# A change to a kernel

A Trainium2 kernel in Tile for eight cores. Each change is traced through the code before it is run; then its result is given, and at the end why.

## The inputs

From the reference program:

~~~python
kernel_name = 'mk_adaln_d1_jaxref_r4_884b7f'
~~~

The reference program's inputs, by name, type and shape, before any split over the cores:

~~~text
L0_attn_x: bfloat16 [2, 1024, 512]
L0_attn_Wq: bfloat16 [512, 2048]
L0_attn_Wk: bfloat16 [512, 512]
L0_attn_Wv: bfloat16 [512, 512]
L0_attn_Wo: bfloat16 [2048, 512]
L0_ffn_w_gate_up: bfloat16 [4096, 512]
L0_ffn_w_proj: bfloat16 [512, 2048]
L0_c: bfloat16 [2, 512]
L0_wmod: bfloat16 [512, 3072]
~~~

## The kernel

This version passes the check below.

~~~python
import ml_dtypes
import numpy as np
import concourse.bass as bass
import concourse.tile as tile
from concourse import mybir
BF = mybir.dt.bfloat16
F32 = mybir.dt.float32
AF = mybir.ActivationFunctionType
ALU = mybir.AluOpType
AX = mybir.AxisListType
EIGHT = ("core_a", "core_b", "hbm")
GROUPS = [list(range(8))]
S = 1024
def input_shard_spec():
    return {
        "L0_attn_x": (None, EIGHT, None),
        "L0_attn_Wq": (None, EIGHT),
        "L0_attn_Wk": (None, EIGHT),
        "L0_attn_Wv": (None, EIGHT),
        "L0_ffn_w_gate_up": (EIGHT, None),
        "L0_ffn_w_proj": (None, EIGHT),
        "L0_wmod": (None, EIGHT),
    }
def _tables():
    half = 32
    inv = 1.0 / 10000.0 ** (np.arange(half, dtype=np.float32) / half)
    ang = np.arange(S, dtype=np.float32)[:, None] * inv[None, :].astype(np.float32)
    cos = np.cos(ang).T
    sin = np.sin(ang).T
    c = np.tile(cos, (4, 1))
    s = np.concatenate([-sin, sin, -sin, sin], axis=0)
    ident = np.eye(128, dtype=np.float32)
    perm = ident[:, np.arange(128) ^ 32]
    cst = np.concatenate([ident, perm], axis=1)
    rope = np.concatenate([c, s], axis=1)
    return cst.astype(ml_dtypes.bfloat16), rope.astype(ml_dtypes.bfloat16)
class Steps:
    def __init__(self):
        self.now = 0
        self.due = []
    def later(self, delay, fn):
        self.due.append((self.now + delay, fn))
    def tick(self):
        self.now += 1
        run = [f for t, f in self.due if t <= self.now]
        self.due = [(t, f) for t, f in self.due if t > self.now]
        for f in run:
            f()
    def drain(self):
        while self.due:
            self.tick()
def kernel(tc, ins, outs):
    nc = tc.nc
    x, wq, wk, wv, wo = (ins["L0_attn_" + n] for n in ("x", "Wq", "Wk", "Wv", "Wo"))
    wgu, wpr, cin, wmod = (ins[n] for n in ("L0_ffn_w_gate_up", "L0_ffn_w_proj", "L0_c", "L0_wmod"))
    out = outs[0]
    cst_np, rope_np = _tables()
    cst_d = nc.inline_tensor(cst_np, name="cst_tab")
    rope_d = nc.inline_tensor(rope_np, name="rope_tab")
    V, A, G, T = nc.vector, nc.scalar, nc.gpsimd, nc.tensor
    SYNC = mybir.DependencyInfo(mybir.DependencyClass.Sync, mybir.DependencyReason.DATA)
    st = Steps()
    later = st.later
    with (
        tc.sbuf_pool(name="const", bufs=1) as cp,
        tc.sbuf_pool(name="work", bufs=2) as wp,
        tc.sbuf_pool(name="pw", bufs=4) as pw,
        tc.psum_pool(name="ps_o", bufs=2) as ps_o,
        tc.psum_pool(name="ps_g", bufs=2) as ps_g,
    ):
        s_cm = tc.psum_pool(name="ps_s", bufs=2)
        ps_s = s_cm.__enter__()
        def gbank(dt=F32, shape=(128, 512)):
            return ps_g.tile(list(shape), dt, name="g", tag="g")
        def ctile(shape, dt, name):
            return cp.tile(shape, dt, name=name)
        xs = [ctile([128, 512], BF, f"xs{b}") for b in range(2)]
        cst = ctile([128, 256], BF, "cst")
        c8 = ctile([8, 128], BF, "c8")
        wqkv = ctile([128, 4, 448], BF, "wqkv")
        rope = ctile([128, 2, S], BF, "rope")
        wo_sb = ctile([128, 16, 512], BF, "wo_sb")
        zmine = [ctile([128, 512], BF, f"zm{b}") for b in range(2)]
        zall = [ctile([128, 8, 512], BF, f"za{b}") for b in range(2)]
        mmine = ctile([128, 12], BF, "mmine")
        mall = ctile([128, 8, 12], BF, "mall")
        wg_a = ctile([128, 8, 4, 512], BF, "wg_a")
        wp_a = ctile([128, 8, 2, 512], BF, "wp_a")
        ot = [ctile([128, 8, 256], BF, f"ot{b}") for b in range(2)]
        at = [ctile([128, 8, 256], BF, f"at{b}") for b in range(2)]
        ones = ctile([128, 128], BF, "ones")
        neghalf = ctile([128, 1], F32, "neghalf")
        qT = [[ctile([128, 2, 512], BF, f"qT{b}{h}") for h in range(2)] for b in range(2)]
        kz = [[ctile([128, 2, 512], BF, f"kz{b}{h}") for h in range(2)] for b in range(2)]
        v1 = [[ctile([128, 4, 65], BF, f"v1{b}{h}") for h in range(2)] for b in range(2)]
        mod = ctile([128, 24, 2], F32, "mod")
        gbc = ctile([128, 2, 2, 512], BF, "gbc")
        wb = [ctile([128, 4, 448], BF, f"wb{b}") for b in range(2)]
        ident, perm = cst[:, 0:128], cst[:, 128:256]
        early_cm = tc.sbuf_pool(name="early", bufs=1)
        ep = early_cm.__enter__()
        wm = ep.tile([128, 4, 384], BF, name="wm")
        wg_in = ep.tile([128, 4, 512], BF, name="wg_in")
        wp_in = ep.tile([128, 4, 256], BF, name="wp_in")
        wg_m = ep.tile([128, 4, 512], BF, name="wg_m")
        wp_m = ep.tile([128, 2, 512], BF, name="wp_m")
        shared = [t[:] for t in (*zall, mall, wg_a, wp_a, *at)]
        with (
            tc.manual_schedule(),
            tc.collective(replica_groups=GROUPS, shared_outs=shared, sems=11) as cc,
        ):
            sem = iter(cc.sems)
            def exchange(dst, src, **pat):
                s_ = next(sem)
                inc = cc.remote_dma_broadcast_einops(dst, src, remote_sem=s_, **pat)
                return cc.wait_inc(s_, inc, acquire=[dst])
            nc.sync.dma_start(out=xs[0][:], in_=x[0])
            nc.scalar.dma_start(out=c8[:], in_=cin[:, :].rearrange("b (k p) -> (b k) p", p=128))
            nc.scalar.dma_start(out=cst[:, 0:128], in_=cst_d[:, 0:128])
            nc.sync.dma_start(out=wm[:], in_=wmod[:, :].rearrange("(k p) n -> p k n", p=128))
            nc.scalar.dma_start(out=wg_in[:], in_=wgu[:, :].rearrange("(t p) d -> p t d", p=128))
            nc.sync.dma_start(out=xs[1][:], in_=x[1])
            nc.sync.dma_start(out=wqkv[:, :, 0:256], in_=wq[:, :].rearrange("(k p) n -> p k n", p=128))
            nc.scalar.dma_start(out=wqkv[:, :, 256:320], in_=wk[:, :].rearrange("(k p) n -> p k n", p=128))
            nc.sync.dma_start(out=wqkv[:, :, 320:384], in_=wk[:, :].rearrange("(k p) n -> p k n", p=128))
            nc.scalar.dma_start(out=wqkv[:, :, 384:448], in_=wv[:, :].rearrange("(k p) n -> p k n", p=128))
            zero = ctile([128, 512], BF, "zero")
            V.memset(zero[:], 0.0)
            for b in range(2):
                for h in range(2):
                    V.memset(kz[b][h][64:128, 0, :], 0.0)
                    V.memset(kz[b][h][0:64, 1, :], 0.0)
            G.memset(neghalf[:], -0.5)
            G.memset(ones[:], 1.0)
            for b in range(2):
                for h in range(2):
                    G.memset(v1[b][h][:, :, 64:65], 1.0)
            def warm(n):
                w_ = ps_o.tile([128, 512], F32, name="warm", tag="o")
                for _ in range(n):
                    T.matmul(w_[:], lhsT=zero[:, 0:128], rhs=zero[:], start=True, stop=True)
            def rstd(var_ap, mul, eps, name):
                ve = wp.tile([128, 1], F32, name="ve_" + name, tag="ve")
                V.tensor_scalar(out=ve[:], in0=var_ap, scalar1=mul, scalar2=eps, op0=ALU.mult, op1=ALU.add)
                rs = wp.tile([128, 1], F32, name="rs_" + name, tag="rs")
                G.tensor_tensor(out=rs[:], in0=ve[:], in1=neghalf[:], op=ALU.pow)
                return rs
            def ln_stats(src, name):
                s6 = wp.tile([128, 6], F32, name="st_" + name, tag="st")
                V.bn_stats(out=s6[:], in_=src)
                mv = wp.tile([128, 2], F32, name="mv_" + name, tag="mv")
                V.bn_aggr(out=mv[:], in_=s6[:])
                return mv, rstd(mv[:, 1:2], 1.0, 1e-5, name)
            def ln_apply(src, dst, mv, rs):
                return V.tensor_scalar(out=dst, in0=src, scalar1=mv[:, 0:1], scalar2=rs[:], op0=ALU.subtract, op1=ALU.mult)
            def transpose4(src_chunks):
                pt = gbank(BF, (128, 4, 128))
                for i, s_ in enumerate(src_chunks):
                    T.transpose(pt[:, i, :], s_, ident)
                return pt
            v3 = lambda a: a.rearrange("p (g e) -> p g e", e=64)
            def quant(src, n, name):
                ng = n // 64
                sc = wp.tile([128, 4 * ng], F32, name="sc" + name, tag="sc")
                scb = ctile([128, 4 * ng], BF, "scb" + name)
                th = ctile([128, 4 * ng], F32, "th" + name)
                dst = ep.tile([128, 4, n], BF, name="q" + name)
                ab = [ep.tile([128, n], BF, name="ab" + name, tag="ab", bufs=4) for t in range(4)]
                sg = [ep.tile([128, n], BF, name="sg" + name, tag="sg", bufs=4) for t in range(4)]
                def red(t0, t1):
                    V.tensor_reduce(out=sc[:, t0 * ng:t1 * ng], in_=src[:, t0:t1, :].rearrange("p t (g e) -> p (t g) e", e=64),
                                    axis=AX.X, op=ALU.add, apply_absolute_value=True)
                def scales():
                    V.tensor_scalar(out=scb[:], in0=sc[:], scalar1=1.0 / 64.0, scalar2=1e-8, op0=ALU.mult, op1=ALU.max)
                    V.tensor_scalar(out=th[:], in0=scb[:], scalar1=0.501953125, scalar2=None, op0=ALU.mult)
                def act(t):
                    A.activation(ab[t][:], src[:, t, :], AF.Abs)
                    A.activation(sg[t][:], src[:, t, :], AF.Sign)
                def pool(t):
                    bc = lambda a: a[:, t * ng:(t + 1) * ng].unsqueeze(2).broadcast_to([128, ng, 64])
                    G.tensor_tensor(out=v3(sg[t][:]), in0=v3(sg[t][:]), in1=bc(scb[:]), op=ALU.mult)
                    G.tensor_tensor(out=v3(ab[t][:]), in0=v3(ab[t][:]), in1=bc(th[:]), op=ALU.subtract)
                def fin(t):
                    V.scalar_tensor_tensor(out=dst[:, t, :], in0=ab[t][:], scalar=0.0, in1=sg[t][:], op0=ALU.is_gt, op1=ALU.mult)
                return red, scales, act, pool, fin, dst
            g_red, g_scales, g_act, g_pool, g_fin, qg = quant(wg_in, 512, "g")
            def flip(q_, c, dst):
                pt = transpose4([q_[:, t, c * 128:(c + 1) * 128] for t in range(4)])
                later(1, lambda: A.copy(dst[:, c, :], pt[:].rearrange("p a b -> p (a b)")))
            zt = [wp.tile([128, 512], BF, name=f"z{b}", tag="z") for b in range(2)]
            warm(8)
            m0 = ln_stats(xs[0][:], "a0")
            ln_apply(xs[0][:], zt[0][:], *m0)
            cps = ps_o.tile([128, 8], BF, name="cps", tag="o")
            T.transpose(cps[:], c8[:], ident[0:8, 0:8])
            pt = transpose4([zt[0][:, i * 128:(i + 1) * 128] for i in range(4)])
            ct = ctile([128, 8], BF, "ct")
            V.tensor_copy(ct[:], cps[:])
            cth = ctile([128, 8], F32, "cth")
            A.activation(cth[:], ct[:], AF.Tanh, scale=0.5)
            V.tensor_copy(zmine[0][:], pt[:].rearrange("p a b -> p (a b)"))
            exchange(zall[0][:], zmine[0][:], repeat="R p f -> S p R f")
            cs1 = ctile([128, 8], F32, "cs1")
            V.scalar_tensor_tensor(out=cs1[:], in0=cth[:], scalar=1.0, in1=ct[:], op0=ALU.add, op1=ALU.mult)
            csil = ctile([128, 2, 4], BF, "csil")
            V.tensor_scalar(out=csil[:].rearrange("p b k -> p (b k)"), in0=cs1[:], scalar1=0.5, scalar2=None, op0=ALU.mult)
            mps = ps_o.tile([128, 3, 2], F32, name="mps", tag="o")
            for i in range(3):
                for k in range(4):
                    T.matmul(mps[:, i, :], lhsT=wm[:, k, i * 128:(i + 1) * 128], rhs=csil[:, :, k], start=(k == 0), stop=(k == 3))
            mflat = mps[:].rearrange("p a b -> p (a b)")
            V.tensor_copy(mmine[:, 0:6], mflat)
            m_done = V.tensor_tensor(out=mmine[:, 6:12], in0=mflat, in1=mmine[:, 0:6], op=ALU.subtract)
            exchange(mall[:], mmine[:], repeat="R p f -> S p R f")
            m1 = ln_stats(xs[1][:], "a1")
            warm(15)
            g_red(0, 2)
            ln_apply(xs[1][:], zt[1][:], *m1)
            g_red(2, 4)
            pt1 = transpose4([zt[1][:, i * 128:(i + 1) * 128] for i in range(4)])
            for t in range(3):
                g_act(t)
            A.copy(zmine[1][:], pt1[:].rearrange("p a b -> p (a b)"))
            warm(5)
            def after(dma, inst):
                tc.add_manual_dep(dma.ins, inst.ins.name, SYNC, reason="keep the DMA engines free for the exchange")
            after(nc.sync.dma_start(out=cst[:, 128:256], in_=cst_d[:, 128:256]), m_done)
            after(nc.sync.dma_start(out=rope[:], in_=rope_d[:, :].rearrange("p (t s) -> p t s", t=2)), m_done)
            after(nc.sync.dma_start(out=wp_in[:], in_=wpr[:, :].rearrange("(t p) h -> p t h", p=128)), m_done)
            exchange(zall[1][:], zmine[1][:], repeat="R p f -> S p R f")
            V.tensor_tensor(out=mod[:].rearrange("p (r i) b -> p r (i b)", i=3), in0=mall[:, :, 0:6], in1=mall[:, :, 6:12], op=ALU.add)
            sab = ctile([128, 4, 2], BF, "sab")
            V.tensor_copy(sab[:], mod[:, 0:4, :])
            cap = ctile([128, 4, 2], F32, "cap")
            V.tensor_scalar(out=cap[:], in0=mod[:, 4:8, :], scalar1=1.0, scalar2=None, op0=ALU.add)
            def scale_w(b):
                for k in range(4):
                    if k % 2:
                        A.activation(wb[b][:, k, :], wqkv[:, k, :], AF.Copy, scale=cap[:, k, b:b + 1])
                    else:
                        V.tensor_scalar(out=wb[b][:, k, :], in0=wqkv[:, k, :], scalar1=cap[:, k, b:b + 1], scalar2=None, op0=ALU.mult)
            scale_w(0)
            g_scales()
            g_act(3)
            for t in range(4):
                g_pool(t)
            bps = ps_o.tile([128, 3, 2], F32, name="bps", tag="o")
            for m in range(3):
                for k in range(4):
                    T.matmul(bps[:, m, :], lhsT=wqkv[:, k, m * 128:(m + 1) * 128], rhs=sab[:, k, :], start=(k == 0), stop=(k == 3))
            qb = ctile([128, 3, 2], F32, "qb")
            V.tensor_copy(qb[:], bps[:])
            bvp = ps_o.tile([1, 2, 64], F32, name="bvp", tag="o")
            for b in range(2):
                for k in range(4):
                    T.matmul(bvp[:, b, :], lhsT=sab[:, k, b:b + 1], rhs=wqkv[:, k, 384:448], start=(k == 0), stop=(k == 3))
            bv = ctile([1, 2, 64], BF, "bv")
            V.tensor_copy(bv[:], bvp[:])
            cbp = ctile([128, 4, 2], F32, "cbp")
            gate = ctile([128, 2, 4, 2], F32, "gate")
            def gates():
                V.tensor_scalar(out=cbp[:], in0=mod[:, 16:20, :], scalar1=1.0, scalar2=None, op0=ALU.add)
                for gi, base in ((0, 8), (1, 20)):
                    src = mod[:, base:base + 4, :]
                    gs = wp.tile([128, 4, 2], F32, name=f"gs{gi}", tag="gs")
                    V.tensor_scalar(out=gs[:], in0=src, scalar1=0.0, scalar2=2.0, op0=ALU.is_ge, op1=ALU.mult)
                    ng_ = wp.tile([128, 4, 2], F32, name=f"gn{gi}", tag="gn")
                    V.tensor_scalar(out=ng_[:], in0=src, scalar1=-1.0, scalar2=None, op0=ALU.mult)
                    ga_ = wp.tile([128, 4, 2], F32, name=f"gab{gi}", tag="gab")
                    V.tensor_tensor(out=ga_[:], in0=ng_[:], in1=src, op=ALU.max)
                    V.tensor_scalar(out=ga_[:], in0=ga_[:], scalar1=0.25, scalar2=0.5 if gi else 1.0, op0=ALU.max, op1=ALU.mult)
                    V.scalar_tensor_tensor(out=gate[:, gi, :, :], in0=gs[:], scalar=-1.0, in1=ga_[:], op0=ALU.add, op1=ALU.mult)
            def gate_rows(b, gi):
                dg = wp.tile([128, 4, 128], BF, name="dg", tag="dg")
                for k in range(4):
                    V.tensor_scalar(out=dg[:, k, :], in0=ident, scalar1=gate[:, gi, k, b:b + 1], scalar2=None, op0=ALU.mult)
                def mm():
                    gp = gbank()
                    T.matmul(gp[:], lhsT=ones[:], rhs=dg[:].rearrange("p a b -> p (a b)"), start=True, stop=True)
                    later(1, lambda: A.copy(gbc[:, b, gi, :], gp[:]))
                later(1, mm)
            def qkv_atoms(b, half, on_act):
                za = zall[b]
                r0 = half * 4
                ts = slice(half * 512, half * 512 + 512)
                def qk(m):
                    pp = gbank()
                    for k in range(4):
                        T.matmul(pp[:], lhsT=wb[b][:, k, m * 128:(m + 1) * 128], rhs=za[:, r0:r0 + 4, k * 128:(k + 1) * 128],
                                 start=(k == 0), stop=(k == 3))
                    qs = wp.tile([128, 512], BF, name="qs", tag="qs")
                    t1 = wp.tile([128, 512], BF, name="t1", tag="t1")
                    t2 = wp.tile([128, 512], BF, name="t2", tag="t2")
                    def evac():
                        if on_act:
                            A.activation(qs[:], pp[:], AF.Identity, bias=qb[:, m, b:b + 1])
                        else:
                            V.tensor_scalar(out=qs[:], in0=pp[:], scalar1=qb[:, m, b:b + 1], scalar2=None, op0=ALU.add)
                        later(1, rot)
                    def rot():
                        pr = gbank()
                        T.matmul(pr[:], lhsT=perm, rhs=qs[:], start=True, stop=True)
                        G.tensor_tensor(out=t1[:], in0=qs[:], in1=rope[:, 0, ts], op=ALU.mult)
                        V.tensor_tensor(out=t2[:], in0=pr[:], in1=rope[:, 1, ts], op=ALU.mult)
                        if m < 2:
                            V.tensor_tensor(out=qT[b][half][:, m, :], in0=t1[:], in1=t2[:], op=ALU.add)
                        else:
                            for hf in range(2):
                                ps = slice(64 * hf, 64 * hf + 64)
                                V.tensor_tensor(out=kz[b][half][ps, hf, :], in0=t1[ps, :], in1=t2[ps, :], op=ALU.add)
                    later(1, evac)
                def vv():
                    vp = gbank(F32, (128, 4, 64))
                    for j in range(4):
                        for k in range(4):
                            T.matmul(vp[:, j, :], lhsT=za[:, r0 + j, k * 128:(k + 1) * 128], rhs=wb[b][:, k, 384:448], start=(k == 0), stop=False)
                        T.matmul(vp[:, j, :], lhsT=ones[0:1, :], rhs=bv[:, b, :], start=False, stop=True)
                    later(1, lambda: V.tensor_copy(v1[b][half][:, :, 0:64], vp[:]))
                nop = lambda: None
                return [lambda: qk(2), nop, lambda: qk(0), nop, lambda: qk(1), nop, vv]
            t12 = ctile([128, 2, 512], BF, "t12")
            t22 = [ctile([128, 512], BF, f"t22{h}") for h in range(2)]
            def qkv_all(b):
                za = zall[b]
                def proj(m):
                    pp = ps_s.tile([128, 2, 512], F32, name="pp", tag="s")
                    for k in range(4):
                        for hf in range(2):
                            T.matmul(pp[:, hf, :], lhsT=wb[b][:, k, m * 128:(m + 1) * 128],
                                     rhs=za[:, 4 * hf:4 * hf + 4, k * 128:(k + 1) * 128], start=(k == 0), stop=(k == 3))
                    qs = wp.tile([128, 2, 512], BF, name="qs2", tag="qs2")
                    A.activation(qs[:], pp[:], AF.Identity, bias=qb[:, m, b:b + 1])
                    return qs
                def rot(m, qs):
                    for half in range(2):
                        pr = gbank()
                        T.matmul(pr[:], lhsT=perm, rhs=qs[:, half, :], start=True, stop=True)
                        t1, t2 = t12[:, half, :], t22[half]
                        ts = slice(half * 512, half * 512 + 512)
                        A.copy(t2[:], pr[:])
                        V.tensor_tensor(out=t1, in0=qs[:, half, :], in1=rope[:, 0, ts], op=ALU.mult)
                        V.tensor_tensor(out=t2[:], in0=t2[:], in1=rope[:, 1, ts], op=ALU.mult)
                        if m < 2:
                            V.tensor_tensor(out=qT[b][half][:, m, :], in0=t1, in1=t2[:], op=ALU.add)
                        else:
                            for hf in range(2):
                                ps = slice(64 * hf, 64 * hf + 64)
                                V.tensor_tensor(out=kz[b][half][ps, hf, :], in0=t1[ps], in1=t2[ps, :], op=ALU.add)
                def vv(half):
                    vp = ps_o.tile([128, 4, 64], F32, name="vp", tag="o")
                    for j in range(4):
                        for k in range(4):
                            T.matmul(vp[:, j, :], lhsT=za[:, half * 4 + j, k * 128:(k + 1) * 128], rhs=wb[b][:, k, 384:448], start=(k == 0), stop=False)
                        T.matmul(vp[:, j, :], lhsT=ones[0:1, :], rhs=bv[:, b, :], start=False, stop=True)
                    A.copy(v1[b][half][:, :, 0:64], vp[:])
                s2 = proj(2)
                s0 = proj(0)
                rot(2, s2)
                g_fin(0)
                g_fin(1)
                s1 = proj(1)
                rot(0, s0)
                g_fin(2)
                vv(0)
                rot(1, s1)
                vv(1)
                g_fin(3)
            fst = [{} for _ in range(2)]
            def wo_atoms(b):
                F = fst[b]
                def mm(j0):
                    if j0 == 0:
                        F["wop"] = gbank()
                    for j in range(j0, j0 + 4):
                        T.matmul(F["wop"][:], lhsT=at[b][:, j // 2, (j % 2) * 128:(j % 2) * 128 + 128], rhs=wo_sb[:, j, :],
                                 start=(j == 0), stop=(j == 15))
                    if j0 == 12:
                        later(1, ln2)
                def ln2():
                    x1 = F["x1"] = lp.tile([128, 512], F32, name=f"x1{b}")
                    V.tensor_tensor(out=x1[:], in0=F["wop"][:], in1=gbc[:, b, 0, :], op=ALU.mult)
                    V.tensor_tensor(out=x1[:], in0=x1[:], in1=xs[b][:], op=ALU.add)
                    mv, rs = ln_stats(x1[:], f"f{b}")
                    def fin():
                        z2 = wp.tile([128, 512], BF, name="z2", tag="z")
                        ln_apply(x1[:], z2[:], mv, rs)
                        later(1, lambda: tr(z2))
                    later(1, fin)
                def tr(z2):
                    pt = transpose4([z2[:, i * 128:(i + 1) * 128] for i in range(4)])
                    h2 = F["h2"] = lp.tile([128, 4, 128], BF, name=f"h2{b}")
                    def ev():
                        for k in range(4):
                            V.tensor_scalar(out=h2[:, k, :], in0=pt[:, k, :], scalar1=cbp[:, k, b:b + 1],
                                            scalar2=mod[:, 12 + k, b:b + 1], op0=ALU.mult, op1=ALU.add)
                    later(1, ev)
                return [lambda j=j: mm(j) for j in (0, 4, 8, 12)]
            def gu_atoms(b, wide, sq_eng):
                F = fst[b]
                def half(pg, hc, i0):
                    for i in (i0, i0 + 1):
                        r, o_ = (hc + i) // 4, ((hc + i) % 4) * 128
                        for k in range(4):
                            T.matmul(pg[:, i, :], lhsT=wg_a[:, r, k, o_:o_ + 128], rhs=F["h2"][:, k, :], start=(k == 0), stop=(k == 3))
                def gate_done():
                    pg = F["pg"]
                    th = wp.tile([128, 4, 128], BF, name="th", tag="th")
                    u = F["u"] = wp.tile([128, 4, 128], BF, name="u", tag="u")
                    def a1():
                        A.activation(th[:], pg, AF.Tanh, scale=0.5)
                        later(1, lambda: V.scalar_tensor_tensor(out=u[:], in0=th[:], scalar=1.0, in1=pg, op0=ALU.add, op1=ALU.mult))
                    later(0 if wide else 1, a1)
                def up_done(j):
                    pu, u = F["pu"], F["u"]
                    if j == 0:
                        F["hh"] = lp.tile([128, 16, 128], BF, name=f"hh{b}", tag="hh")
                        F["sq"] = lp.tile([128, 16, 128], BF, name=f"sq{b}", tag="sq")
                    hh, sq = F["hh"], F["sq"]
                    js = slice(4 * j, 4 * j + 4)
                    def a1():
                        V.tensor_tensor(out=hh[:, js, :], in0=u[:], in1=pu, op=ALU.mult)
                        if sq_eng is A:
                            A.activation(sq[:, js, :], hh[:, js, :], AF.Square)
                        else:
                            G.tensor_tensor(out=sq[:, js, :], in0=hh[:, js, :], in1=hh[:, js, :], op=ALU.mult)
                    later(1, a1)
                def atom(j, w):
                    if w % 2 == 0:
                        t_ = wide.tile([128, 4, 128], F32, name="gu", tag="t") if wide else gbank(F32, (128, 4, 128))
                        F["pg" if w == 0 else "pu"] = t_[:]
                    if w < 2:
                        half(F["pg"], 4 * j, 2 * w)
                        if w == 1:
                            gate_done()
                    else:
                        half(F["pu"], 16 + 4 * j, 2 * (w - 2))
                        if w == 3:
                            up_done(j)
                return [lambda j=j, w=w: atom(j, w) for j in range(4) for w in range(4)]
            def zhalf(b, c):
                return zall[b][:].rearrange("p r f -> p (r f)").rearrange("p (c r f) -> p c r f", c=2, r=8)[:, c]
            def proj_atoms(b):
                F = fst[b]
                def mm(c, j0):
                    cs_ = slice(256 * c, 256 * c + 256)
                    if j0 == 0:
                        F["yp", c] = gbank(F32, (128, 256))
                    for j in range(j0, j0 + 8):
                        T.matmul(F["yp", c][:], lhsT=F["hh"][:, j, :], rhs=wp_a[:, j // 2, j % 2, cs_], start=(j == 0), stop=(j == 15))
                    if j0 == 8:
                        later(2, lambda: fin(c))
                def ss():
                    sp_ = ps_o.tile([128, 1], F32, name="sp", tag="o")
                    for j in range(16):
                        T.matmul(sp_[:], lhsT=F["sq"][:, j, :], rhs=ones[:, 0:1], start=(j == 0), stop=(j == 15))
                    def r():
                        F["rr"] = rstd(sp_[:], 1.0 / 8192.0, float(np.finfo(np.float32).eps), f"r{b}")
                    later(1, r)
                def fin(c):
                    cs_ = slice(256 * c, 256 * c + 256)
                    y1 = wp.tile([128, 256], F32, name="y1", tag="y1")
                    V.scalar_tensor_tensor(out=y1[:], in0=F["yp", c][:], scalar=F["rr"][:], in1=gbc[:, b, 1, cs_], op0=ALU.mult, op1=ALU.mult)
                    y = wp.tile([128, 256], BF, name="y", tag="y")
                    V.tensor_tensor(out=y[:], in0=y1[:], in1=F["x1"][:, cs_], op=ALU.add)
                    dst = (zhalf(b, 0), zhalf(0, 1) if b else at[0][:])[c]
                    exchange(dst, y[:], repeat="R p f -> S p R f")
                    nc.sync.dma_start(out=out[b].rearrange("(r p) f -> p r f", p=128)[:, :, cs_], in_=dst)
                return [lambda c=c, j=j: mm(c, j) for c in range(2) for j in (0, 8)], ss
            groups = []
            for b in range(2):
                for qi in range(8):
                    for g0 in range(0, qi + 1, 2):
                        groups.append((b, qi, g0, min(2, qi + 1 - g0)))
            stile, ptile, otile = {}, {}, {}
            def emit_s(i):
                b, qi, g0, n = groups[i]
                s_ = stile[i] = ps_s.tile([128, 2, 2, 2, 128], F32, name="s", tag="s")
                for kk in range(n):
                    kb = g0 + kk
                    ks = slice(kb % 4 * 128, kb % 4 * 128 + 128)
                    q_ = slice(qi % 4 * 128, qi % 4 * 128 + 128)
                    for hf in range(2):
                        T.matmul(s_[:, kk, hf, :, :], lhsT=kz[b][kb // 4][:, hf, ks], rhs=qT[b][qi // 4][:, :, q_], start=True, stop=True)
            def emit_exp(i):
                n = groups[i][3]
                p_ = ptile[i] = pw.tile([128, 2, 2, 2, 128], BF, name="p", tag="p")
                A.activation(p_[:, 0:n], stile.pop(i)[:, 0:n], AF.Exp, scale=0.125)
            def emit_mask(i):
                b, qi, g0, n = groups[i]
                if g0 + n == qi + 1:
                    pd = ptile[i][:, n - 1].rearrange("p a b c -> p (a b) c")
                    G.affine_select(out=pd, in_=pd, pattern=[[0, 4], [1, 128]], base=0, channel_multiplier=-1,
                                    compare_op=ALU.is_ge, fill=0.0)
            def emit_pv(i):
                b, qi, g0, n = groups[i]
                if g0 == 0:
                    otile[b, qi] = ps_o.tile([128, 4, 65], F32, name="o", tag="o")
                o, p_ = otile[b, qi], ptile.pop(i)
                for kk in range(n):
                    kb = g0 + kk
                    for h in range(4):
                        T.matmul(o[:, h, :], lhsT=p_[:, kk, h % 2, h // 2, :], rhs=v1[b][kb // 4][:, kb % 4, :],
                                 start=(kb == 0 and h == 0), stop=(kb == qi), skip_group_check=True)
                if g0 + n == qi + 1:
                    later(1, lambda: normalize(b, qi))
            def normalize(b, qi):
                o = otile.pop((b, qi))
                rc = wp.tile([128, 4], F32, name="rc", tag="rc")
                V.reciprocal(out=rc[:], in_=o[:, :, 64])
                on = wp.tile([128, 4, 64], BF, name="on", tag="on")
                V.tensor_tensor(out=on[:], in0=o[:, :, 0:64], in1=rc[:].unsqueeze(2).broadcast_to([128, 4, 64]), op=ALU.mult)
                def tr():
                    op = ps_o.tile([128, 2, 128], BF, name="op", tag="o")
                    for c in range(2):
                        T.transpose(op[:, c, :], on[:, 2 * c:2 * c + 2, :].rearrange("p a b -> p (a b)"), ident)
                    def ev():
                        V.tensor_copy(ot[b][:, qi, :], op[:].rearrange("p a b -> p (a b)"))
                        if qi == 7:
                            exchange(at[b][:], ot[b][:], rearrange="R p S f -> S p R f")
                    later(1, ev)
                later(1, tr)
            def run(atoms):
                for a in atoms:
                    st.tick()
                    a()
            qkv_all(0)
            p_red, p_scales, p_act, p_pool, p_fin, qp = quant(wp_in, 256, "p")
            def send_g():
                exchange(wg_a[:], wg_m[:], repeat="R p c h -> S p R c h")
            def send_p():
                exchange(wp_a[:], wp_m[:], repeat="R p c h -> S p R c h")
            def p_start():
                p_red(0, 4)
                p_scales()
            def p_two(t):
                p_act(t)
                p_pool(t)
            for h in range(4):
                nc.sync.dma_start(out=wo_sb[:, 4 * h:4 * h + 4, :], in_=wo[512 * h:512 * (h + 1), :].rearrange("(j p) n -> p j n", p=128))
            nb = len(groups) // 2
            seq0 = [[] for _ in range(nb)]
            seq1 = [[] for _ in range(nb)]
            def put(seq, at_, atoms, every=1):
                for k, a in enumerate(atoms):
                    seq[min(nb - 1, at_ + k // every)].append(a)
            put(seq0, 0, [lambda c=c: flip(qg, c, wg_m) for c in range(4)] + [lambda: None, send_g])
            put(seq0, 1, [lambda: scale_w(1)])
            put(seq0, 3, qkv_atoms(1, 0, False))
            put(seq0, 8, [p_start] + [lambda t=t: p_two(t) for t in range(4)])
            put(seq0, 13, [lambda t=t: p_fin(t) for t in range(4)], 2)
            put(seq0, 16, [lambda c=c: flip(qp, c, wp_m) for c in range(2)] + [lambda: None, send_p])
            put(seq0, 13, qkv_atoms(1, 1, False))
            put(seq1, 0, [gates] + [lambda b=b, gi=gi: gate_rows(b, gi) for gi in range(2) for b in range(2)])
            emit_s(0)
            late = None
            for i in range(nb):
                if i + 1 < nb:
                    emit_s(i + 1)
                emit_exp(i)
                st.tick()
                emit_mask(i)
                if i > 1:
                    emit_pv(i - 2)
                for a in seq0[i]:
                    a()
            emit_pv(nb - 2)
            emit_pv(nb - 1)
            st.drain()
            early_cm.__exit__(None, None, None)
            late_cm = tc.sbuf_pool(name="late", bufs=1, reuse_waits="tile")
            lp = late_cm.__enter__()
            gu0 = gu_atoms(0, None, G)
            put(seq1, 5, wo_atoms(0))
            put(seq1, 12, gu0[:8])
            emit_s(nb)
            for i in range(nb, 2 * nb):
                if i + 1 < 2 * nb:
                    emit_s(i + 1)
                emit_exp(i)
                st.tick()
                emit_mask(i)
                if i > nb + 1:
                    emit_pv(i - 2)
                for a in seq1[i - nb]:
                    a()
            emit_pv(2 * nb - 2)
            emit_pv(2 * nb - 1)
            run(gu0[8:])
            s_cm.__exit__(None, None, None)
            t_cm = tc.psum_pool(name="ps_t", bufs=4, reuse_waits="tile")
            ps_t = t_cm.__enter__()
            p0, ss0 = proj_atoms(0)
            run(wo_atoms(1))
            run([lambda: (ss0(), p0[0](), p0[1]()), lambda: (p0[2](), p0[3]())])
            st.drain()
            run(gu_atoms(1, ps_t, A))
            p1, ss1 = proj_atoms(1)
            st.drain()
            run([lambda: (p1[0](), p1[2](), p1[1](), ss1(), p1[3]())])
            st.drain()
            t_cm.__exit__(None, None, None)
            late_cm.__exit__(None, None, None)
~~~

## The check

Each version is built for the chip and then run in the instruction-level simulator with its race detector on. The run must end, and the outputs must be finite and agree with the reference within bounds. A version can fail by a data race, a semaphore race, a deadlock, NaN or inf, wrong values, a read of memory that it has not written, or a refusal by the build. The simulator fills memory that was never written with NaN and refuses most reads of bytes that still belong to an earlier tile. Tile gives a tile its slot at its first write; tiles of one tag take their slots in the order in which the code first writes them, while other ready work may be reordered; a deadlock over slots is found when the kernel is built. The race detector takes semaphore waits and drains, with what follows from them, as order. Queue order serves between TensorE's matmuls and transposes, except in the row-tile case below; on another engine it does not order a compute instruction's write after an earlier compute instruction's read, whatever the distance. It also counts as data races, when nothing orders them, two engines on one PSUM bank and 32-partition quadrant, reads included; two matmuls from different row tiles of one tiling mode into one bank and quadrant; and two Pool instructions in which different Q7 cores both read or both write the same 16 partitions, the cores being counted from each operand's start partition. A wait on an engine's compute instruction covers its earlier compute instructions. Most reads of SBUF or PSUM bytes last written under another tensor's name are refused, padding included.

## Change 1, to the kernel above

~~~diff
--- before.py
+++ after.py
@@ -135,6 +135,10 @@
             for b in range(2):
                 for h in range(2):
                     G.memset(v1[b][h][:, :, 64:65], 1.0)
+            sel = ctile([128, 2], BF, "sel")
+            G.memset(sel[:], 0.0)
+            G.memset(sel[0:64, 0:1], 1.0)
+            G.memset(sel[64:128, 1:2], 1.0)
             def warm(n):
                 w_ = ps_o.tile([128, 512], F32, name="warm", tag="o")
                 for _ in range(n):
@@ -279,6 +283,79 @@
                     T.matmul(gp[:], lhsT=ones[:], rhs=dg[:].rearrange("p a b -> p (a b)"), start=True, stop=True)
                     later(1, lambda: A.copy(gbc[:, b, gi, :], gp[:]))
                 later(1, mm)
+            nm = [ctile([128, 6], BF, f"nm{b}") for b in range(2)]
+            qk_scale = [ctile([128, 1], F32, f"qks{b}") for b in range(2)]
+            bad = [ctile([1, 1], mybir.dt.int32, f"bad{b}") for b in range(2)]
+            def norm_mm(b, m, half, sq):
+                nps = gbank(F32, (128, 4, 2))
+                for j in range(4):
+                    T.matmul(nps[:, j, :], lhsT=sq[:, j * 128:(j + 1) * 128], rhs=sel[:], start=True, stop=True)
+                return lambda: V.tensor_reduce(out=nm[b][:, 2 * m + half:2 * m + half + 1], in_=nps[:].rearrange("p a b -> p (a b)"),
+                                               axis=AX.X, op=ALU.max)
+            def norm_atoms(b):
+                F = {}
+                def a0():
+                    n2 = wp.tile([128, 2], BF, name="n2", tag="n2")
+                    V.tensor_reduce(out=n2[:, 0:1], in_=nm[b][:, 0:4], axis=AX.X, op=ALU.max)
+                    V.tensor_reduce(out=n2[:, 1:2], in_=nm[b][:, 4:6], axis=AX.X, op=ALU.max)
+                    F["n2"] = n2
+                def a1():
+                    tp = gbank(BF, (1, 2, 128))
+                    for i in range(2):
+                        T.transpose(tp[:, i, :], F["n2"][:, i:i + 1], ident)
+                    F["tp"] = tp
+                def a2():
+                    m2 = wp.tile([1, 2], F32, name="m2", tag="m2")
+                    V.tensor_reduce(out=m2[:], in_=F["tp"][:], axis=AX.X, op=ALU.max)
+                    pr = wp.tile([1, 1], F32, name="npr", tag="npr")
+                    V.tensor_tensor(out=pr[:], in0=m2[:, 0:1], in1=m2[:, 1:2], op=ALU.mult)
+                    sc = wp.tile([1, 1], BF, name="nsc", tag="nsc")
+                    V.tensor_scalar(out=sc[:], in0=pr[:], scalar1=64.0 * 3600.0, scalar2=0.125, op0=ALU.is_le, op1=ALU.mult)
+                    V.tensor_scalar(out=bad[b][:], in0=sc[:], scalar1=0.0, scalar2=None, op0=ALU.is_equal)
+                    F["sc"] = sc
+                def a3():
+                    bp = gbank(F32, (128, 1))
+                    T.matmul(bp[:], lhsT=ones[0:1, :], rhs=F["sc"][:], start=True, stop=True)
+                    F["bp"] = bp
+                return [a0, a1, a2, a3, lambda: V.tensor_copy(qk_scale[b][:], F["bp"][:])]
+            def exact_attention(b):
+                sf = zall[0][:].rearrange("p r f -> p (r f)").bitcast(F32)[:, 0:1024]
+                pf = zall[0][:].rearrange("p r f -> p (r f)")[:, 2048:3072]
+                ptf = zall[0][:].rearrange("p r f -> p (r f)")[:, 3072:4096]
+                s_ = ps_s.tile([128, 1024], F32, name="sx", tag="s")
+                pt = gbank(BF, (128, 8, 128))
+                o = ps_o.tile([128, 65], F32, name="ox", tag="o")
+                on = wp.tile([128, 4, 64], BF, name="onx", tag="on")
+                mx = wp.tile([128, 2], F32, name="mx", tag="rc")
+                for qi in range(8):
+                    n = (qi + 1) * 128
+                    for h in range(4):
+                        hf, m = h % 2, h // 2
+                        ps = slice(64 * hf, 64 * hf + 64)
+                        for c in range(0, n, 512):
+                            w = min(512, n - c)
+                            T.matmul(s_[:, c:c + w], lhsT=qT[b][qi // 4][ps, m, qi % 4 * 128:qi % 4 * 128 + 128],
+                                     rhs=kz[b][c // 512][ps, hf, 0:w], start=True, stop=True)
+                        A.activation(sf[:, 0:n], s_[:, 0:n], AF.Copy, scale=0.125)
+                        G.affine_select(out=sf[:, n - 128:n], in_=sf[:, n - 128:n], pattern=[[-1, 128]], base=0, channel_multiplier=1,
+                                        compare_op=ALU.is_ge, fill=-3.0e38)
+                        V.tensor_reduce(out=mx[:, 0:1], in_=sf[:, 0:n], axis=AX.X, op=ALU.max)
+                        V.tensor_scalar(out=sf[:, 0:n], in0=sf[:, 0:n], scalar1=mx[:, 0:1], scalar2=None, op0=ALU.subtract)
+                        A.activation(pf[:, 0:n], sf[:, 0:n], AF.Exp)
+                        for kb in range(qi + 1):
+                            T.transpose(pt[:, kb, :], pf[:, kb * 128:(kb + 1) * 128], ident)
+                        V.tensor_copy(ptf[:, 0:n], pt[:].rearrange("p a b -> p (a b)")[:, 0:n])
+                        for kb in range(qi + 1):
+                            T.matmul(o[:], lhsT=ptf[:, kb * 128:(kb + 1) * 128], rhs=v1[b][kb // 4][:, kb % 4, :], start=(kb == 0), stop=(kb == qi))
+                        V.reciprocal(out=mx[:, 1:2], in_=o[:, 64:65])
+                        V.tensor_scalar(out=on[:, h, :], in0=o[:, 0:64], scalar1=mx[:, 1:2], scalar2=None, op0=ALU.mult)
+                    for c in range(2):
+                        T.transpose(pt[:, c, :], on[:, 2 * c:2 * c + 2, :].rearrange("p a b -> p (a b)"), ident)
+                    V.tensor_copy(ot[b][:, qi, :], pt[:, 0:2, :].rearrange("p a b -> p (a b)"))
+            def guard(b):
+                flag = nc.values_load(bad[b][0:1, 0:1], min_val=0, max_val=1)
+                with tc.If(flag != 0, preferred_fallthrough_block=False):
+                    exact_attention(b)
             def qkv_atoms(b, half, on_act):
                 za = zall[b]
                 r0 = half * 4
@@ -291,12 +368,15 @@
                     qs = wp.tile([128, 512], BF, name="qs", tag="qs")
                     t1 = wp.tile([128, 512], BF, name="t1", tag="t1")
                     t2 = wp.tile([128, 512], BF, name="t2", tag="t2")
+                    nsq = wp.tile([128, 512], BF, name="nsq", tag="nsq")
                     def evac():
                         if on_act:
                             A.activation(qs[:], pp[:], AF.Identity, bias=qb[:, m, b:b + 1])
                         else:
                             V.tensor_scalar(out=qs[:], in0=pp[:], scalar1=qb[:, m, b:b + 1], scalar2=None, op0=ALU.add)
+                        G.tensor_tensor(out=nsq[:], in0=qs[:], in1=qs[:], op=ALU.mult)
                         later(1, rot)
+                        later(2, lambda: later(1, norm_mm(b, m, half, nsq)))
                     def rot():
                         pr = gbank()
                         T.matmul(pr[:], lhsT=perm, rhs=qs[:], start=True, stop=True)
@@ -331,6 +411,11 @@
                     qs = wp.tile([128, 2, 512], BF, name="qs2", tag="qs2")
                     A.activation(qs[:], pp[:], AF.Identity, bias=qb[:, m, b:b + 1])
                     return qs
+                def norms(m, qs):
+                    for half in range(2):
+                        nsq = wp.tile([128, 512], BF, name="nsq", tag="nsq")
+                        V.tensor_tensor(out=nsq[:], in0=qs[:, half, :], in1=qs[:, half, :], op=ALU.mult)
+                        norm_mm(b, m, half, nsq)()
                 def rot(m, qs):
                     for half in range(2):
                         pr = gbank()
@@ -356,15 +441,17 @@
                 s2 = proj(2)
                 s0 = proj(0)
                 rot(2, s2)
-                g_fin(0)
-                g_fin(1)
+                norms(2, s2)
                 s1 = proj(1)
                 rot(0, s0)
-                g_fin(2)
+                norms(0, s0)
+                g_fin(0)
                 vv(0)
                 rot(1, s1)
+                norms(1, s1)
                 vv(1)
-                g_fin(3)
+                for t in range(1, 4):
+                    g_fin(t)
             fst = [{} for _ in range(2)]
             def wo_atoms(b):
                 F = fst[b]
@@ -484,7 +571,7 @@
             def emit_exp(i):
                 n = groups[i][3]
                 p_ = ptile[i] = pw.tile([128, 2, 2, 2, 128], BF, name="p", tag="p")
-                A.activation(p_[:, 0:n], stile.pop(i)[:, 0:n], AF.Exp, scale=0.125)
+                A.activation(p_[:, 0:n], stile.pop(i)[:, 0:n], AF.Exp, scale=qk_scale[groups[i][0]][:])
             def emit_mask(i):
                 b, qi, g0, n = groups[i]
                 if g0 + n == qi + 1:
@@ -516,6 +603,7 @@
                     def ev():
                         V.tensor_copy(ot[b][:, qi, :], op[:].rearrange("p a b -> p (a b)"))
                         if qi == 7:
+                            guard(b)
                             exchange(at[b][:], ot[b][:], rearrange="R p S f -> S p R f")
                     later(1, ev)
                 later(1, tr)
@@ -551,6 +639,8 @@
             put(seq0, 16, [lambda c=c: flip(qp, c, wp_m) for c in range(2)] + [lambda: None, send_p])
             put(seq0, 13, qkv_atoms(1, 1, False))
             put(seq1, 0, [gates] + [lambda b=b, gi=gi: gate_rows(b, gi) for gi in range(2) for b in range(2)])
+            for a in norm_atoms(0):
+                a()
             emit_s(0)
             late = None
             for i in range(nb):
@@ -572,6 +662,8 @@
             gu0 = gu_atoms(0, None, G)
             put(seq1, 5, wo_atoms(0))
             put(seq1, 12, gu0[:8])
+            for a in norm_atoms(1):
+                a()
             emit_s(nb)
             for i in range(nb, 2 * nb):
                 if i + 1 < 2 * nb:
~~~

### Trace

1. The hunks in order.
 - Hunk 1: const tile `sel` [128,2] bf16, three Pool memsets, one starting at partition 64.
 - Hunk 2: const tiles `nm`, `qk_scale`, `bad`; `norm_mm` (tag "g"), `norm_atoms` (tags "n2", "m2", "npr", "nsc", "g"), `exact_attention` (scratch in `zall[0]`, tags "s", "g", "o", "on", "rc"), `guard` (register load and `tc.If`).
 - Hunk 3: `nsq` in `qkv_atoms`, with a norm queued after `rot`.
 - Hunks 4 and 5: `norms` in `qkv_all`, and `g_fin` calls moved.
 - Hunk 6: exp scale becomes `qk_scale[...]`.
 - Hunk 7: `guard(b)` before the `at` exchange.
 - Hunks 8 and 9: `norm_atoms(0)` and `norm_atoms(1)` before each `emit_s`.

2. Space, bytes per partition.
 - Const tiles before the change, largest first: `wg_a` 32768, `wo_sb`, `zall` and `wp_a` 16384 each, `ot`, `at`, `qT` and `kz` 8192 each, `wb` 7168, `rope` and `gbc` 4096 each, `t12`+`t22` 4096, `wqkv` 3584. With the small ones the sum is 147360.
 - Work tags sum to 11648 per buffer, 23296 for two. `pw` is 8192.
 - Early: 3072+4096+2048+4096+2048, `qg` 4096, `qp` 2048, and "ab"+"sg" 8192 give 29696.
 - Total 208544. New: seven 32-byte const tiles (224), `nsq` 2048, four small tags 256, so 211072.
 - The Trainium skill's SBUF page gives about 208 KiB usable, 212992. About 1.9 KiB remains. PSUM pools are unchanged at 2+2+4 banks.

3. `sel`. `G.memset(sel[:], 0.0)` is followed by `G.memset(sel[64:128, 1:2], 1.0)`. Cores counted from partition 64 differ from those of the first memset, so do two cores write the same bytes unordered? The bytes overlap under one tile, so Tile records a write-after-write dependency and emits the wait. The two small memsets share no partition. This closes provided the same-engine dependency becomes a wait, as Tile owns all semaphores. Every element is written before the first matmul.

4. `norm_mm`. `lhsT=sq[:, j*128:(j+1)*128]` [128,128] and `rhs=sel[:]` [128,2] give [128,2] for j=0..3. Each is a complete matmul with `start=True`, so clearing bits over the bank harms no data. The reduce takes 8 values to one bf16 column, 2m+half. For m=0,1,2 and half=0,1 the columns are 0..5, all written before `nm[b][:, 0:4]` and `[:, 4:6]` are read. The reduction is a maximum, not a sum, so no low-precision accumulation is involved.

5. `norm_atoms`. The transpose of `n2[:, i:i+1]` gives [1,128] bf16, unit step, even length, and a 256-byte offset for i=1. By the PSUM page, each element lands at its own address. `m2` is [1,2] and the product [1,1]. `is_le` times 0.125 is exact in bf16. `bad` gets 0 or 1 as int32. The K=1 matmul with `ones[0:1, :]` spreads the scale to 128 rows, and `qk_scale` is fp32 [128,1], a legal activation scale. Each engine and memory is legal: VectorE reads PSUM, Pool never does.

6. Slots in `qkv_all`. "qs2" has two buffers: s2, s0, s1. `proj(1)` needs s2 released, and `rot(2, s2)` and `norms(2, s2)` both precede it. Each `nps` is reduced at once, so tag "g" never holds more than one unread tile here. All four `g_fin` calls still precede the first `flip`.

7. Slots in the first loop (nb=20). `qkv_atoms(1,0)` starts at i=3.
 - i=3: pp2. i=4: evac. i=5: pr2 read at once, pp0 written. i=6: nps2 takes pr2's slot, then evac of pp0. i=7: reduce, pr0, pp1.
 - Two open tiles at most. i=11 ends with the last reduce.

8. The second set starts at 13 beside `flip(qp, ...)`.
 - i=16: norm, evac, first flip. i=17: reduce, rot, copy of the flip, second flip (ptF1), then qk(1) (ppC).
 - Tick 18 runs the norm queued at 16 first, while ptF1 and ppC are both unread; `A.copy` and the evac come later in code. Is this a slot deadlock?
 - The new matmul waits for a slot. The ScalarE copy of ptF1 needs only transposes already issued, and the exp ahead of it needs scores issued at i=17. Neither depends on the waiting matmul, so this other ready work can go ahead and free the slot. No cycle exists.

9. The tail. At i=19 come rot and vv; in the drain come the last norm and then its reduce. `st.drain()` ends before `norm_atoms(1)`, so all six columns of `nm[1]` exist. `qk_scale[1]` precedes `emit_exp(nb)`.

10. `guard(0)` runs in the drain, after `ev` wrote `ot[0][:, 7, :]`. All "s" tiles of batch 0 have been read by exps and "g" and "o" are free, so the block's tiles can get slots. `bad[0]` was written long before.

11. `guard(1)` runs in `run(gu0[8:])`: tick 1 normalize, tick 2 transpose, tick 3 `ev` and guard. `ps_s` is still open. Tag "g" holds `pg` of j=2, whose tanh comes after the guard, and `pu` of j=1 was read at tick 1. One slot is free for `pt`, so the block does not need `pg` released. "o" is free after the `op` copy.

12. Branch body. Score chunks of at most 512 columns stay within a bank. `pt` [128,8,128] bf16 is exactly one bank. `sf` uses bytes 0..4095 of `zall[0]`, `pf` 4096..6143, `ptf` 6144..8191; no overlap. Row halves alternate between heads into one bank, but the ScalarE read lies between them.

13. Suspicion: in batch 1 `zall[0]` is also the target of `exchange` for y of batch 0, which another core may send before this core leaves its branch. Nothing printed makes the sender wait for a remote `guard(1)`. This matters only if the branch is taken.

14. Is it taken? It requires max|q|²·max|k|² above 64·3600 = 230400. Layer-normed inputs with ordinary weights give squared norms near 64 and a product of a few thousand. The baseline's unshifted exp already passes on these inputs. The input draw is not printed, but a taken branch is unlikely. Untaken, `ot` keeps its values and the scale is 0.125 exactly, so outputs equal the baseline's.

15. Semaphores. The exchanges are still zall twice, mall, wg, wp, at twice, and y four times: 11, equal to `sems=11`. The guard adds none.

16. Weighing. No certain fault is found. The riskiest new access is the conditional use of `zall[0]`, closed for these inputs by `is_le` against 64·3600. Remaining risks are the Pool memset at partition 64, the third "g" tile at tick 18, the thin SBUF margin and the `If` under the manual schedule. The forecast is a pass.

Verdict before the run: it passes the check (chance of passing: 70 in 100).

### Result

The version passed the check.

## Why change 1 passed

A near version deadlocked:

~~~text
concourse.bass_interp.DeadlockException: Deadlock detected!
Tile g_2632 (needed by I-2620, BassTileConditionalBlock from kernel.py::359) is waiting for a slot of tag 'g' (without tag= or offset=, a tile's tag is its name) of pool 'ps_g' (bufs=2); only 1 of that tag's slots is held (by g_2583), but this control-flow block can't start until as many are free as its body uses.
If the tiles on a line above must be live at the same time, raise bufs= for their tag or give some of them another tag.
Core 0, ins I-3477, InstRemoteDMABroadcastHostgenTriggerAnt from kernel.py::115 deadlocked waiting for instruction I-2697, InstTensorCopy from kernel.py::356 to complete in instruction I-3477
[cut]
~~~

From that version to this one:

~~~diff
--- before.py
+++ after.py
@@ -323,11 +323,14 @@
                 pf = zall[0][:].rearrange("p r f -> p (r f)")[:, 2048:3072]
                 ptf = zall[0][:].rearrange("p r f -> p (r f)")[:, 3072:4096]
+                s_ = ps_s.tile([128, 1024], F32, name="sx", tag="s")
+                pt = gbank(BF, (128, 8, 128))
+                o = ps_o.tile([128, 65], F32, name="ox", tag="o")
+                on = wp.tile([128, 4, 64], BF, name="onx", tag="on")
+                mx = wp.tile([128, 2], F32, name="mx", tag="rc")
                 for qi in range(8):
                     n = (qi + 1) * 128
-                    on = wp.tile([128, 4, 64], BF, name="onx", tag="on")
                     for h in range(4):
                         hf, m = h % 2, h // 2
                         ps = slice(64 * hf, 64 * hf + 64)
-                        s_ = ps_s.tile([128, 1024], F32, name="sx", tag="s")
                         for c in range(0, n, 512):
                             w = min(512, n - c)
@@ -337,22 +340,17 @@
                         G.affine_select(out=sf[:, n - 128:n], in_=sf[:, n - 128:n], pattern=[[-1, 128]], base=0, channel_multiplier=1,
                                         compare_op=ALU.is_ge, fill=-3.0e38)
-                        mx = wp.tile([128, 1], F32, name="mx", tag="mx")
-                        V.tensor_reduce(out=mx[:], in_=sf[:, 0:n], axis=AX.X, op=ALU.max)
-                        V.tensor_scalar(out=sf[:, 0:n], in0=sf[:, 0:n], scalar1=mx[:], scalar2=-100.0, op0=ALU.subtract, op1=ALU.max)
+                        V.tensor_reduce(out=mx[:, 0:1], in_=sf[:, 0:n], axis=AX.X, op=ALU.max)
+                        V.tensor_scalar(out=sf[:, 0:n], in0=sf[:, 0:n], scalar1=mx[:, 0:1], scalar2=None, op0=ALU.subtract)
                         A.activation(pf[:, 0:n], sf[:, 0:n], AF.Exp)
-                        pt = gbank(BF, (128, 8, 128))
                         for kb in range(qi + 1):
                             T.transpose(pt[:, kb, :], pf[:, kb * 128:(kb + 1) * 128], ident)
                         V.tensor_copy(ptf[:, 0:n], pt[:].rearrange("p a b -> p (a b)")[:, 0:n])
-                        o = ps_o.tile([128, 65], F32, name="ox", tag="o")
                         for kb in range(qi + 1):
                             T.matmul(o[:], lhsT=ptf[:, kb * 128:(kb + 1) * 128], rhs=v1[b][kb // 4][:, kb % 4, :], start=(kb == 0), stop=(kb == qi))
-                        rc = wp.tile([128, 1], F32, name="rcx", tag="rcx")
-                        V.reciprocal(out=rc[:], in_=o[:, 64:65])
-                        V.tensor_scalar(out=on[:, h, :], in0=o[:, 0:64], scalar1=rc[:], scalar2=None, op0=ALU.mult)
-                    op = ps_o.tile([128, 2, 128], BF, name="opx", tag="o")
+                        V.reciprocal(out=mx[:, 1:2], in_=o[:, 64:65])
+                        V.tensor_scalar(out=on[:, h, :], in0=o[:, 0:64], scalar1=mx[:, 1:2], scalar2=None, op0=ALU.mult)
                     for c in range(2):
-                        T.transpose(op[:, c, :], on[:, 2 * c:2 * c + 2, :].rearrange("p a b -> p (a b)"), ident)
-                    V.tensor_copy(ot[b][:, qi, :], op[:].rearrange("p a b -> p (a b)"))
+                        T.transpose(pt[:, c, :], on[:, 2 * c:2 * c + 2, :].rearrange("p a b -> p (a b)"), ident)
+                    V.tensor_copy(ot[b][:, qi, :], pt[:, 0:2, :].rearrange("p a b -> p (a b)"))
             def guard(b):
                 flag = nc.values_load(bad[b][0:1, 0:1], min_val=0, max_val=1)
~~~

The riskiest place is the slots that the `tc.If` body needs. `ps_g` has `bufs=2`, and the near version's message states the rule: a control-flow block "can't start until as many are free as its body uses".

There, `pt = gbank(BF, (128, 8, 128))` stood inside the head loop, so successive `pt` tiles asked for both slots of tag 'g'. One was held by g_2583. The message does not name that tile; it is likely the `pg` of j=2. In `run(gu0[8:])` the third tick runs `ev`, and so `guard(1)`, before the queued `a1` that reads `pg`. The readers that would free the slot stand behind the block. At `guard(0)` every "g" tile has already been read in code order.

The passing version creates `pt` once, before `for qi in range(8)`, and uses it for the output transposes too. The body then needs one "g" slot, and `pu` of j=1, read on the first of those ticks, has left one free. `s_` and `o` are likewise single tiles.

The arithmetic is unchanged if the flag is 0: `scalar1=64.0 * 3600.0, scalar2=0.125, op0=ALU.is_le` then gives the old scale exactly. Whether the fallback ran is not shown.

On a chip. No chip run of this version is shown, and a pass in the simulator leaves that open.

The trace in hindsight. The forecast was right. Step 11 decided it: `pg` stays open and one slot suffices for `pt`.

Step 13 is false in "Nothing printed makes the sender wait for a remote `guard(1)`". `run(wo_atoms(1))` stands before the `p0` matmuls; its matmuls read `at[1]`, which waits for every core's push of `ot[1]`, issued after that core's `guard(1)`. TensorE matmuls complete in program order, so the y of batch 0 follows.

The recount of step 2 gives the same 211072 bytes, and step 15 the same 11 exchanges. The result settles the build doubts: the third "g" tile of step 8, the space margin and the `If` under the manual schedule. Step 14 rested on a guess about the inputs' norms.

To carry over. When a conditional block is added to a Tile kernel with small PSUM pools, count for each tag the slots its body uses against those still held by tiles whose readers stand after the block. A tile created in a loop inside the body can claim every slot of its tag.
